# A change to a kernel

A Trainium2 kernel in raw Bass. Each change is traced through the code before it is run; then its result is given, and at the end why.

## The inputs

From the reference program:

~~~python
kernel_name = 'mk_flamingo_gated_d2_seqx_r4_36c070'
~~~

The reference program's inputs, by name, type and shape:

~~~text
x: float32 [8, 256, 512]
ctx_2048: float32 [8, 256, 512]
g_xattn: float32 [2]
g_ffn: float32 [2]
L0_ffn_w_gate_up: float32 [4096, 512]
L0_ffn_w_proj: float32 [512, 2048]
L1_xattn_q_w: float32 [512, 512]
L1_xattn_q_b: float32 [512]
L1_xattn_k_w: float32 [512, 512]
L1_xattn_k_b: float32 [512]
L1_xattn_v_w: float32 [512, 512]
L1_xattn_v_b: float32 [512]
L1_xattn_k_img_w: float32 [512, 512]
L1_xattn_k_img_b: float32 [512]
L1_xattn_v_img_w: float32 [512, 512]
L1_xattn_v_img_b: float32 [512]
L1_xattn_o_w: float32 [512, 512]
L1_xattn_o_b: float32 [512]
L1_xattn_norm_q_w: float32 [512]
L1_xattn_norm_k_w: float32 [512]
L1_xattn_norm_k_img_w: float32 [512]
L1_ffn_w_norm: float32 [512]
L1_ffn_w_gv: float32 [4096, 512]
L1_ffn_w_out: float32 [512, 2048]
~~~

## The kernel

This version passes the check below. Parts that the changes do not touch are left out, as marked.

~~~python
from collections import namedtuple
from contextlib import ExitStack
import concourse.bass as bass
from concourse import mybir
ALU = mybir.AluOpType
ACT = mybir.ActivationFunctionType
F32 = mybir.dt.float32
BF16 = mybir.dt.bfloat16
F16 = mybir.dt.float16
U16T = mybir.dt.uint16
AX_X = mybir.AxisListType.X
P = 128
D = 512
KD = D // P
HID = 2048
KH = HID // P
NB = 8
S = 256
TB = S // P
NT = NB * TB
NH = 16
DH = D // NH
HH = NH // 2
NG = NH // 4
HV = DH + 1
TRI = S + P
SCALE = float(DH) ** -0.5
W_COLS = KD * 2 * HID + KH * D
UP_AT = KD * 2 * HID
W_STEP = W_COLS // NB
UNIT = W_STEP // 3
LN_EPS = 1e-5
MAGIC = 1.5 * 2.0 ** 23
NEG = -1e30
Sems = namedtuple("Sems", """
    ld_cst ld_gc ld_x0 ld_x1 ld_kt0 ld_kt1 ld_rv0 ld_rv1 ld_w00 ld_w01 ld_w02 ld_w1a ld_w1b ld_wk ld_wk2 ld_wv ld_sel ld_wqo ld_kb ld_row ld_wn
# ... lines 37 to 43 stand in the diff
    c_pv c_pvr c_pjq c_qss c_qinv c_qn c_qt c_qtr c_po c_xo c_const c_vb c_vo c_vor c_bias c_xb
    d_st d_line d_hw d_xr d_tq d_q d_sv d_qt d_g d_gu d_sg d_u d_so d_tu d_u16 d_ut d_last d_lasta d_lastv d_y d_res
""".split())
# ... lines 47 to 49 left out
    def up(self):
        self.n += 1
        return self.sem, 1
    def now(self):
        return self.sem, self.n
class Ring:
    def __init__(self, banks, order):
        self.banks, self.order = banks, order
        assert len(order) % len(banks) == 0
        self.index = {o[0]: k for k, o in enumerate(order) if o}
    def bank(self, name):
        return self.banks[self.index[name] % len(self.banks)]
    def freed(self, name, turn):
        k = self.index[name]
        while True:
            k -= len(self.banks)
            if k < 0:
                k += len(self.order)
                turn -= 1
            if self.order[k]:
                _, sem, n, j, late = self.order[k]
                if turn - late in range(NB):
                    return sem, n * (turn - late) + j + 1
                if turn < -1:
                    return sem, 0
class Places:
    def __init__(self, raised):
        self.raised, self.at, self.last = raised, {}, {}
    def put(self, bank, name, batch):
        sem, n, j, _ = self.raised[name]
        self.at[name, batch] = (bank,) + self.last[bank]
        self.last[bank] = (sem, n * batch + j + 1)
    def turn(self, turn, orders):
        for bank, names in zip((4, 5, 6, 7), orders):
            for name in names.split():
                batch = turn - self.raised[name][3]
                if batch in range(NB) and (name, batch) not in self.at:
                    self.put(bank, name, batch)
# ... lines 88 to 108 left out
    return bass.AP(tensor=v.tensor, offset=v.offset, ap=[v.ap[0], (0, 2), v.ap[1]])
# ... lines 110 to 113 left out
def build(nc, x, ctx, ctxT, gates, w0, w1, wkv, wqo, vec, wnorm, wqk, cols, cst, masks, selq, selc, out):
    with ExitStack() as stack:
        def sb(name, shape, dt):
            return stack.enter_context(nc.sbuf_tensor(name, shape, dt))
        X = sb("X", [P, NT * D], F32)
        W0 = sb("W0", [P, W_COLS], BF16)
        W1 = sb("W1", [P, W_COLS], BF16)
        ARENA = sb("ARENA", [P, 20416], F32)
        KEEP = [("identf", (P,), F32), ("identb", (P,), BF16), ("ones", (DH,), F32), ("gate", (4,), F32), ("tgate", (4,), F32),
                ("minus_half", (4,), F32), ("abs_sum", (24,), F32), ("scl", (24,), F32), ("wscale", (4,), F32), ("mv", (2, 2), F32),
                ("stats", (2, 6), F32), ("ve", (2,), F32), ("rstd", (2,), F32), ("mean", (2,), F32), ("ss", (3, 8), F32),
                ("sm", (3, 4), F32), ("selc", (4, P), BF16), ("trip", (P,), BF16), ("row", (D,), F32), ("qbias", (D,), BF16), ("cols", (12,), F32),
                ("nqk", (4,), F32), ("mvd", (2, 2), F32), ("statsd", (2, 6), F32), ("rstdd", (2,), F32), ("ri", (2,), F32), ("slope", (2,), F32),
                ("shift", (2,), F32), ("smd", (4, 2), F32), ("sv", (2, 2), F32), ("warm", (2,), F32), ("wmax", (16,), F32), ("hs", (4,), F32), ("yv", (2,), F32), ("yi", (2,), F32), ("um", (2, 4), F32), ("so", (2, 2), F32)]
        keep, kept = views(ARENA, KEEP)
# ... lines 129 to 133 left out
        bufA = area(rest, [("wkv", (2, KD * D), F32), ("xn", (TB, D), F32), ("QT", (2 * KD, S), F32), ("KT", (2 * KD, S), F32),
                           ("RV", (2 * TB, D), F32), ("PT", (8, TRI), F32), ("OT", (KD, S), F32), ("tmp", (TB, D), F32), ("kv", (2, D), F32),
                           ("block", (P,), BF16), ("maskS", (4, P), BF16), ("maskT", (4, P), BF16), ("selq", (2, P), BF16), ("count", (2, DH), F32),
                           ("NM", (TB, NH), F32), ("MHL", (2 * TB, P), BF16), ("MTA", (2, S), BF16), ("rec", (TB, NH), F32)])
        w1f = W1[:, :].bitcast(F32)
        scrA = area(w1f, [("raw0", (3, UNIT), F32), ("raw1", (2, UNIT), F32), ("a", (4, UNIT), BF16), ("sg", (4, UNIT), BF16),
                          ("s", (3, UNIT), BF16), ("t", (UNIT,), BF16), ("m", (UNIT,), BF16),
                          ("SS", (2, S), F32)])
        pre = area(W0[:, :].bitcast(F32), [("cst", (2 * P,), F32), ("masks", (8 * P,), F32), ("selq", (2 * P,), F32), ("selc", (4 * P,), F32)])
        below, CT = rest[:, 0:rest.free_size() - KD * S], rest[:, rest.free_size() - KD * S:].rearrange("p (k s) -> p k s", k=KD)
        bufB = area(below, [("wqo", (2, KD * D), F32), ("xn", (TB, D), F32), ("XT", (4, KD * S), F16), ("SG", (2, D), F32), ("h", (3, D), F32),
# ... lines 145 to 147 left out
        w0f = W0[:, :].bitcast(F32)
        bufW = area(w0f, [("K", (TB, D), F32), ("KT", (2 * KD, S), F32), ("QT", (2 * KD, S), F32), ("V", (TB, D), F32),
                          ("u", (TB, HID), F32), ("planes", (2 * KD, S), U16T), ("wqk", (D,), F32)])
        bufW.update({n + "16": v for n, v in area(w0f, [("K", (TB, 2 * D), U16T), ("KT", (2 * KD, 2 * S), U16T), ("QT", (2 * KD, 2 * S), U16T)]).items()})
# ... lines 152 to 154 left out
        bufC = area(below, [("wqo", (2, KD * D), F32), ("F", (TB, D), F32), ("xn", (TB, D), F32), ("PT", (8, 2 * S), F32), ("OT", (KD, S), F32),
                            ("UT", (KH * P,), BF16), ("U16", (HID,), BF16), ("q16", (TB, D), BF16), ("QQ", (TB, D), BF16), ("SG", (2, D), F32),
                            ("h", (TB, D), F32), ("K0", (TB, D), F32), ("sq", (D,), BF16), ("NM", (TB, NH), F32)])
        bufC.update(area(bufC["K0"].rearrange("p a b -> p (a b)"), [("wn", (D,), F32), ("rec", (S,), F32), ("MT", (S,), BF16),
                                                                          ("MHL", (TB, P), BF16)]))
        bufC.update({n + "16": v for n, v in area(below, [("wqo", (2, KD * D), F32), ("F", (TB, 2 * D), U16T), ("xn", (TB, 2 * D), U16T)]).items()})
        CT16 = CT.rearrange("p k s -> p (k s)").bitcast(U16T).rearrange("p (k s) -> p k s", k=KD)
# ... lines 162 to 167 stand in the diff
        by_bank = (2, 3, 0, 1)
        def scores_of(first):
            return [(f"sc{g}", s.a_scr, 4, g, late) for g in (first, first + 1)]
# ... lines 171 to 187 stand in the diff
        for j in range(8):
            raised[f"g{j}"], raised[f"v{j}"] = (s.d_sg, 8, j, 3), (s.d_u, 8, j, 3)
        for g in range(NG):
# ... lines 191 to 215 left out
        for turn in range(3, NB):
# ... lines 217 to 255 left out
        def half(n):
# ... lines 257 to 259 left out
        def sync_program(sp):
# ... lines 261 to 275 left out
            def load_w0(n):
                if n < 3 * NB:
                    sp.wait_ge(s.a_sg, max(0, n - 2))
                    sp.dma_start(scrA["raw0"][:, n % 3, :], w0[:, n * UNIT:(n + 1) * UNIT]
                                 ).then_inc((s.ld_w00, s.ld_w01, s.ld_w02)[n % 3], 16)
            def load_w1(n):
                if n < 3 * NB:
                    sp.wait_ge(s.a_abs, max(0, n - 1))
                    sp.dma_start(scrA["raw1"][:, n % 2, :], w1[:, n * UNIT:(n + 1) * UNIT]).then_inc((s.ld_w1a, s.ld_w1b)[n % 2], 16)
            def store_kv(b, i):
                n = 4 * b + i
                if i < TB:
                    sp.wait_ge(s.a_kb, TB * b + i + 1)
                else:
                    sp.wait_ge(s.a_kvr, n + 1)
                sp.dma_start(kv_store[b, i // 2, i % 2, :, :], staged(b, i)).then_inc((s.st_kv0, s.st_kv1)[n % 2], 16)
            load_keys(0)
            sp.dma_start(bufA["wkv"][:, 0, 0:2 * D], wkv[:, 0:2 * D]).then_inc(s.ld_wk, 16)
            sp.dma_start(keep["row"], vec[:, 0:D]).then_inc(s.ld_kb, 16)
            sp.dma_start(bufA["wkv"][:, 0, 2 * D:KD * D], wkv[:, 2 * D:KD * D]).then_inc(s.ld_wk2, 16)
# ... lines 296 to 300 left out
            sp.dma_start(bufA["wkv"][:, 1, :], wkv[:, KD * D:2 * KD * D]).then_inc(s.ld_wv, 16)
# ... lines 302 to 343 left out
            sp.wait_ge(s.a_kv, 4 * NB)
            sp.dma_start(bufB["wqo"].rearrange("p a b -> p (a b)"), wqo).then_inc(s.ld_wqo, 16)
            sp.wait_ge(s.a_ot, 3 * NB)
            sp.wait_ge(s.a_abs, 3 * NB)
# ... lines 348 to 350 left out
            for n in range(3 * NB):
# ... lines 352 to 359 left out
                sp.dma_start(bufB["raw"][:, n % 2, :], w1[:, n * UNIT:(n + 1) * UNIT]).then_inc((s.ld_w1a, s.ld_w1b)[n % 2], 16)
# ... lines 361 to 364 left out
            def turn_planes(src, done):
                sp.dma_start_transpose(bufW["planes"].rearrange("p a b -> p (a b)").rearrange("p (n s) -> p n s", s=P),
                                       src.rearrange("p a b -> p (a b)")).then_inc(done, 16)
# ... lines 368 to 401 left out
            def store_halves(d, t):
                sp.wait_ge(s.st_out1, 16 * d)
                for n in range(2):
                    sp.wait_ge(s.d_res, TB * d + t + n + 1)
                    sp.dma_start(out[d * TB + t, :, half(n)], xt_of(d, t)[:, half(n)]).then_inc(s.st_out1, 16)
# ... lines 407 to 453 left out
        def tensor_program(pe):
# ... lines 455 to 458 left out
            def part(v, j):
                return v[j * DH:(j + 1) * DH]
            def a_mask(to, mask):
                for m in range(4):
                    for j in range(4):
                        one = part(keep["identb"], j)[:, j * DH:(j + 1) * DH]
                        pe.matmul(strip(to[j], m), part(mask, j)[:, m, :], doubled(one), start=(m == 0), stop=False, skip_group_check=True)
            def a_scores(b, g):
                QT, KT = (bufA[n][:, b % 2 * KD + g, :] for n in ("QT", "KT"))
                pe.wait_ge(s.a_xtr, 2 * b + 2)
                pe.wait_ge((s.ld_kt0, s.ld_kt1)[b % 2], 16 * (b // 2 + 1))
                if (b, g) == (0, 0):
# ... lines 471 to 476 stand in the diff
                for t in range(TB):
                    for j in range(4):
                        mm = pe.matmul(banks[j][:, t * P:t * P + (t + 1) * P], part(QT, j)[:, t * P:(t + 1) * P], part(KT, j)[:, 0:(t + 1) * P],
                                       start=False, stop=(t == 1), skip_group_check=True)
                mm.then_inc(s.a_sc, 1)
            def a_max_turn(turn, b, half):
                pe.wait_ge(*ringA[0].freed(f"mt{half}", turn))
                pe.wait_ge(s.a_mhl, 2 * b + half + 1)
                bank = as16(banks[0], BF16)
                for t in range(TB):
                    mm = pe.transpose(bank[:, t * P:(t + 1) * P], bufA["MHL"][:, 2 * half + t, :], keep["identb"])
                mm.then_inc(s.a_mt, 1)
            def a_probs(b, g):
                QT, KT = (bufA[n][:, b % 2 * KD + g, :] for n in ("QT", "KT"))
                SEL, MT = bufA["selq"][:, g % 2, :], bufA["MTA"][:, g // 2, :]
                pe.wait_ge(s.a_mtr, 2 * b + g // 2 + 1)
                if (b, g) == (0, 0):
# ... lines 494 to 499 stand in the diff
                a_mask(banks[4:8], bufA["maskT"])
                for kb in range(TB):
                    at, q0 = kb * S, kb * P
                    for j in range(4):
                        pe.matmul(banks[4 + j][:, at:at + S - q0], part(KT, j)[:, q0:q0 + P], part(QT, j)[:, q0:S], start=False, stop=False,
                                  skip_group_check=True)
                for kb in range(TB):
                    at, q0 = kb * S, kb * P
                    for j in by_bank:
                        mm = pe.matmul(banks[4 + j][:, at:at + S - q0], part(SEL, j), part(MT, j)[:, q0:S], start=False, stop=True,
                                       skip_group_check=True)
                        if kb == 1:
                            mm.then_inc(s.a_st, 1)
            def a_weigh(turn, b, half):
                RV = bufA["RV"][:, b % 2 * TB:(b % 2 + 1) * TB, :]
                pv = banks[4]
                pe.wait_ge(*ringA[4].freed(f"pv{half}", turn))
                pe.wait_ge((s.ld_rv0, s.ld_rv1)[b % 2], 16 * (b // 2 + 1))
                pe.wait_ge(s.a_ex, 16 * b + 8 * half + 8)
                for n in range(2):
                    for kb in range(TB):
                        at, q0 = kb * S, kb * P
                        for j in range(4):
                            c = (2 * half + n) * P + j * DH
                            mm = pe.matmul(part(pv, j)[:, n * S + q0:(n + 1) * S], RV[:, kb, c:c + DH], bufA["PT"][:, 4 * n + j, at:at + S - q0],
                                           start=(kb == 0), stop=(kb == 1), skip_group_check=True)
                mm.then_inc(s.a_pv, 1)
            def a_sum(turn, b, half):
                total = banks[5]
                pe.wait_ge(s.a_ex, 16 * b + 8 * half + 8)
                pe.wait_ge(*ringA[5].freed(f"sum{half}", turn))
                for n in range(2):
                    for kb in range(TB):
                        at, q0 = kb * S, kb * P
                        for j in range(4):
                            mm = pe.matmul(part(total, j)[:, q0:S], bufA["count"][:, n, :], bufA["PT"][:, 4 * n + j, at:at + S - q0],
                                           start=(kb == 0 and n == 0), stop=(kb == 1 and n == 1), skip_group_check=True)
                mm.then_inc(s.a_sum, 1)
            def a_turn_sums(turn, b):
                if b < NB - 1:
                    pe.wait_ge(*ringA[1].freed("ot2", turn))
                pe.wait_ge(s.a_sumr, 2 * b + 2)
                turned(banks[1 if b < NB - 1 else 5], [scrA["SS"][:, half, t * P:(t + 1) * P] for half in range(2) for t in range(TB)],
                       keep["identf"]).then_inc(s.a_ot, 1)
            def a_turn_out(turn, b):
                pe.wait_ge(s.a_pvr, 2 * b + 2)
                for t in range(TB):
                    pe.wait_ge(*ringA[6 + t].freed(f"ot{t}", turn))
                    turned(banks[6 + t], [bufA["OT"][:, g, t * P:(t + 1) * P] for g in range(NG)], keep["identf"]).then_inc(s.a_ot, 1)
            def a_turn_x(turn, f):
                for t in range(TB):
                    pe.wait_ge(*ringA[6 + t].freed(f"xt{t}", turn))
                    pe.wait_ge(s.a_xn, 2 * f + t + 1)
                    turned(banks[6 + t], [bufA["xn"][:, t, k * P:(k + 1) * P] for k in range(KD)], keep["identf"]).then_inc(s.a_xt, 1)
            def a_project(turn, b, i, ks=range(KD)):
                what, t = i // TB, i % TB
                at = bank_of_kv(b, i)
                bank = banks[at]
                W = bufA["wkv"][:, what, :].rearrange("p (k d) -> p k d", k=KD)
                pe.wait_ge((s.ld_wk, s.ld_wv)[what], 16)
                pe.wait_ge((s.ld_kt0, s.ld_kt1)[b % 2], 16 * (b // 2 + 1))
                if at != 5 and ks[0] == 0:
                    pe.wait_ge(*ringA[at].freed("kv0" if (b, i) == (NB - 1, 3) else f"kv{i}", turn))
                for k in ks:
                    if not what and k == 2:
                        pe.wait_ge(s.ld_wk2, 16)
# ... lines 566 to 577 stand in the diff
                    to = banks[6 + t]
                    pe.wait_ge(*((s.a_ex, 16 * (NB - 2) + 14) if t else (s.a_kvr, 4 * NB - 1)))
                    pe.wait_ge(s.b_xn, t + 1)
                    turned(to, [bufB["xn"][:, t, k * P:(k + 1) * P] for k in range(KD)], keep["identf"]).then_inc(s.b_xt, 1)
            def b_gate_up(b, p, parts=(0, 1), sides=(0, 1)):
                q, first = 8 * b + p, 2 * ((p + 1) % 2)
                if p == 0:
                    pe.wait_ge(*((s.b_x, 16 * b) if b else (s.b_xl, 2)))
                if q == 0:
                    pe.wait_ge(s.a_r, 16)
                    pe.wait_ge(s.a_scr, 4 * NB)
# ... lines 589 to 592 left out
                for part_ in parts:
                    bank, col, done = banks[first + part_], part_ * HID + 2 * p * P, (s.b_g, s.b_gu)[part_]
                    for i in sides:
                        for k in range(KD):
                            at = k * 2 * HID + col + i * P
                            pe.matmul(bank[:, i * S:(i + 1) * S], W0[:, at:at + P], xt_half(b, 0)[:, k, :], start=(k == 0), stop=False)
                            mm = pe.matmul(bank[:, i * S:(i + 1) * S], W0[:, at:at + P], xt_half(b, 1)[:, k, :], start=False, stop=(k == KD - 1))
                    if i:
                        mm.then_inc(done, 1)
            def m_weights():
                pe.wait_ge(s.m_in, 1)
                pe.wait_ge(s.a_abs, 3 * NB)
                pe.wait_ge(s.a_mtr, 2 * NB)
                for j in range(4):
                    pe.matmul(part(banks[0], j)[:, 0:P], keep["ones"], diag, start=True, stop=True, skip_group_check=True)
                for j in range(4):
                    mm = pe.matmul(part(banks[0], j)[:, P:P + 24], keep["ones"], keep["abs_sum"], start=True, stop=True, skip_group_check=True)
                mm.then_inc(s.m_tot, 1)
            pe.wait_ge(s.const, 1)
            for n in range(10):
                pe.matmul(banks[7], bufA["MHL"][:, 0, :], bufA["MHL"].rearrange("p a b -> p (a b)"), start=True, stop=True)
            a_project(0, 0, 0)
# ... lines 615 to 621 stand in the diff
                if not end:
                    a_project(turn, b, 2)
                a_scores(b, 0)
# ... lines 625 to 630 stand in the diff
                if not end:
                    a_project(turn, b, 3, (2, 3))
                if not front:
# ... lines 634 to 647 stand in the diff
                    a_project(turn, b, 3)
                a_probs(b, 1)
                a_scores(b, 2)
# ... lines 651 to 656 stand in the diff
                    a_turn_x(turn, f)
# ... lines 658 to 666 stand in the diff
                    a_project(turn, f, 1)
                else:
                    m_weights()
                    b_gate_up(0, 0, (1,), (0,))
                a_probs(b, 3)
            def b_project(b, p):
                q = 8 * b + p
                if b == 0:
                    pe.wait_ge(s.a_r, 2 * NB + p + 1)
                pe.wait_ge(s.b_hl, q + 1)
                for t in range(TB):
                    if p == 0:
                        pe.wait_ge(*((s.b_xy, 2 * b - 1 + t) if b else (s.a_otr, 3 * NB - 1 + t)))
                    for i in range(2):
                        m = 2 * p + i
                        for what in range(2):
                            mm = pe.matmul(banks[6 + t], hx(q, what)[:, i * S + t * P:i * S + (t + 1) * P], W0[:, UP_AT + m * D:UP_AT + (m + 1) * D],
# ... lines 684 to 693 left out
            def c_product(name, f, src, t, w, ks=range(KD)):
                to, sem, value = bank_c(name, f)
                pe.wait_ge(sem, value)
                for k in ks:
                    mm = pe.matmul(to, src[:, k, t * P:(t + 1) * P], WQ[w][:, k, :], start=(k == 0), stop=(w == "o" and k == KD - 1))
                if w == "q" and ks[-1] == KD - 1:
                    pe.wait_ge(s.c_bias, 1)
                    mm = pe.matmul(to, keep["trip"], keep["qbias"], start=False, stop=True)
# ... lines 702 to 721 left out
            def c_turn(name, f, src, made, n, done):
                for k in range(2):
# ... lines 724 to 726 left out
                    turned(to, [src[:, t, c * P:(c + 1) * P] for c in (2 * k, 2 * k + 1) for t in range(TB)], keep["identf"]).then_inc(done, 1)
# ... lines 728 to 731 left out
            def c_turn_x(f):
                src = bufC["xn"] if f else bufC["F"]
                for t in range(TB):
# ... lines 735 to 737 left out
                    turned(to, [src[:, t, k * P:(k + 1) * P] for k in range(KD)], keep["identf"]).then_inc(s.c_xt, 1)
            def c_scores(b, g):
                QT, KT = (bufW[n][:, b % 2 * KD + g, :] for n in ("QT", "KT"))
# ... lines 741 to 758 left out
            def c_probs(b, g):
                QT, KT = (bufW[n][:, b % 2 * KD + g, :] for n in ("QT", "KT"))
# ... lines 761 to 971 left out
        def scalar_program(act):
            def copy(to, src):
                return act.activation(to, src, ACT.Copy)
            act.wait_ge(s.ld_gc, 32)
            act.activation(keep["tgate"], keep["gate"], ACT.Tanh).then_inc(s.gate, 1)
            def a_signs(b, u):
                n = 3 * b + u
                raw = scrA["raw0"][:, n % 3, :]
                act.wait_ge((s.ld_w00, s.ld_w01, s.ld_w02)[n % 3], 16 * (n // 3 + 1))
                act.wait_ge(s.a_r, max(0, n - 3))
# ... lines 982 to 992 stand in the diff
                    act.wait_ge((s.st_kv0, s.st_kv1)[n % 2], 16 * (n // 2))
                act.wait_ge(s.a_kv, n + 1)
                copy(staged(b, i), banks[bank_of_kv(b, i)]).then_inc(s.a_kvr, 1)
            def a_probs(b, g):
                for k, j in enumerate(by_bank):
# ... lines 998 to 1000 left out
                    act.activation(bufA["PT"][:, h % 8, :], banks[4 + j][:, 0:TRI], ACT.Exp, scale=SCALE).then_inc(s.a_ex, 1)
            def a_weighed(b, half):
                act.wait_ge(s.a_ot, 3 * b)
                act.wait_ge(s.a_pv, 2 * b + half + 1)
                copy(bufA["OT"][:, 2 * half:2 * half + 2, :], banks[4].rearrange("p (a b) -> p a b", a=2)).then_inc(s.a_pvr, 1)
            def a_summed(b, half):
                act.wait_ge(s.a_ot, 3 * b)
                act.wait_ge(s.a_sum, 2 * b + half + 1)
                copy(scrA["SS"][:, half, :], banks[5][:, 0:S]).then_inc(s.a_sumr, 1)
            def a_queries(f, t):
                act.wait_ge(s.a_st, max(0, 16 * (f - 1)))
                act.wait_ge(s.a_xt, 2 * f + t + 1)
                copy(bufA["QT"][:, f % 2 * KD:(f % 2 + 1) * KD, t * P:(t + 1) * P], banks[6 + t].rearrange("p (a b) -> p a b", a=KD)
                     ).then_inc(s.a_xtr, 1)
            def a_abs_sum(b, u):
                n = 3 * b + u
                raw = scrA["raw1"][:, n % 2, :]
                act.wait_ge((s.ld_w1a, s.ld_w1b)[n % 2], 16 * (n // 2 + 1))
                act.activation(raw, raw, ACT.Abs, accum_out=keep["abs_sum"][:, n:n + 1]).then_inc(s.a_abs, 1)
# ... lines 1020 to 1030 left out
            a_signs(0, 0)
            a_queries(0, 0)
            a_queries(0, 1)
# ... lines 1034 to 1077 stand in the diff
                    a_projected(f, 1)
                a_probs(b, 3)
                if not end:
# ... lines 1081 to 1163 left out
            def c_turn_q(f):
# ... lines 1165 to 1168 left out
                for c in range(KD):
                    act.wait_ge(s.c_qt, 2 * f + c // 2 + 1)
                    act.activation(bufW["QT"][:, f % 2 * KD + c, :], bank_c(f"tq{c // 2}", f)[0][:, c % 2 * S:(c % 2 + 1) * S], ACT.Copy,
                                   scale=keep["nqk"][:, c:c + 1]).then_inc(s.c_qtr, 1)
            def c_probs(b, g):
                for j in (0, 2):
# ... lines 1175 to 1177 left out
                    act.activation(bufC["PT"][:, h % 8:h % 8 + 2, :], bank[:, j:j + 2, :], ACT.Exp, scale=SCALE).then_inc(s.c_ex, 1)
# ... lines 1179 to 1186 left out
            def d_gate(d, j):
# ... lines 1188 to 1191 left out
                act.activation(bufC["SG"][:, n % 2, :], bank_c(f"g{j}", d)[0], ACT.Silu, scale=keep["sv"][:, d % 2, t:t + 1]).then_inc(s.d_sg, 1)
            def d_round_u(d, t, n):
                half = bufW["u"][:, t, n * 1024:(n + 1) * 1024]
                act.wait_ge(s.d_so, 2 * d + t + 1)
                act.activation(half, half, ACT.Copy, bias=MAGIC, scale=keep["ss"][:, t, 5:6]).then_inc(s.d_tu, 1)
# ... lines 1197 to 1332 left out
        def vector_program(v):
# ... lines 1334 to 1344 left out
            def stats(f, made, d=""):
# ... lines 1346 to 1353 left out
                v.tensor_scalar(keep["ve" + d], keep["mv" + d][:, :, 1], LN_EPS, None, ALU.add).then_inc(made, 1)
            def normed(f, t, xn, d=""):
                return v.tensor_scalar(xn[:, t, :], xt_of(f, t), keep["mv" + d][:, t, 0:1], keep["rstd" + d][:, t:t + 1],
                                       ALU.subtract, ALU.mult)
            def a_scores(b, g):
                NM = bufA["NM"][:, :, 8 * (g // 2):8 * (g // 2) + 8].rearrange("p t (j n) -> p t j n", n=2)
                v.wait_ge(s.a_sc, 4 * b + g + 1)
                for t in range(TB):
                    got = v.tensor_reduce(NM[:, t, :, g % 2], bank[:, 0:4, t * P:t * P + (t + 1) * P], AX_X, ALU.max, negate=True)
                got.then_inc(s.a_scr, 1)
            def a_max_parts(b, half):
                nm = bufA["NM"][:, :, 8 * half:8 * half + 8].rearrange("p t (j n) -> p t j n", n=2)
                hi, lo = (bufA["MHL"][:, 2 * half:2 * half + 2, :].rearrange("p t (j c) -> p t j c", c=DH)[:, :, :, 2 * n:2 * n + 2]
                          for n in range(2))
                v.wait_ge(s.a_scr, 4 * b + 2 * half + 2)
                v.wait_ge(s.a_mt, max(0, 2 * (b - 1) + half + 1))
# ... lines 1370 to 1372 left out
            def a_max_rows(b, half):
                v.wait_ge(s.a_st, max(0, 16 * (b - 1) + 8 * half + 8))
                v.wait_ge(s.a_mt, 2 * b + half + 1)
                v.tensor_copy(bufA["MTA"][:, half, :], as16(banks[0], BF16)[:, 0:S]).then_inc(s.a_mtr, 1)
            def a_reciprocals(b):
                v.wait_ge(s.a_ot, 3 * b + 1)
                for t in range(TB):
                    sums = banks[5 if b == NB - 1 else 1].rearrange("p (a t j c) -> p a t j c", a=2, t=TB, c=DH)[:, :, t, :, 0:2]
                    got = v.reciprocal(bufA["rec"][:, t, :].rearrange("p (a n j) -> p a n j", a=2, n=2), sums.rearrange("p a j n -> p a n j"))
                got.then_inc(s.a_otr, 1)
            def a_divide(b):
# ... lines 1384 to 1387 left out
                for t in range(TB):
                    r = bufA["rec"][:, t, :]
                    r = bass.AP(tensor=r.tensor, offset=r.offset, ap=[r.ap[0], r.ap[1], (0, DH)])
                    v.wait_ge(s.a_ot, 3 * b + t + 2)
                    v.wait_ge(s.a_xo, max(0, 2 * (b - 1) + t + 1))
                    v.tensor_tensor(bufA["tmp"][:, t, :].rearrange("p (h c) -> p h c", c=DH),
                                    banks[6 + t].rearrange("p (h c) -> p h c", c=DH), r, ALU.mult).then_inc(s.a_otr, 1)
            def a_add_out(b):
                v.wait_ge(s.a_otr, 3 * b + 3)
                for t in range(TB):
                    v.scalar_tensor_tensor(out=xt_of(b, t), in0=bufA["tmp"][:, t, :], scalar=keep["tgate"][:, 0:1], in1=xt_of(b, t),
                                           op0=ALU.mult, op1=ALU.add).then_inc(s.a_xo, 1)
            def a_distance(b, u):
# ... lines 1401 to 1410 stand in the diff
                v.tensor_tensor(t, size, t, ALU.add).then_inc(*own.up())
            def a_ternary(b, u):
                n = 3 * b + u
                sign, t, m = scrA["sg"][:, n % 4, :], scrA["t"], scrA["m"]
                v.wait_ge(*own.now())
                v.tensor_tensor(t, t, m, ALU.mult).then_inc(*own.up())
# ... lines 1417 to 1426 stand in the diff
                v.wait_ge(*own.now())
                v.tensor_tensor(left, row, hi, ALU.subtract).then_inc(*own.up())
                v.wait_ge(*own.now())
                v.tensor_copy(part, left).then_inc(*own.up())
                v.wait_ge(*own.now())
                v.tensor_tensor(left, left, part, ALU.subtract).then_inc(*own.up())
                v.tensor_copy(hi[DH:2 * DH, :], part[DH:2 * DH, :]).then_inc(*own.up())
                v.wait_ge(*own.now())
                v.tensor_copy(hi[2 * DH:3 * DH, :], left[2 * DH:3 * DH, :]).then_inc(s.c_bias, 1)
            def b_turn_first():
                for t in range(TB):
                    part = slice(t * P, (t + 1) * P)
                    v.wait_ge(s.b_xh, t + 1)
                    v.tensor_tensor(xt_half(0, 1)[:, :, part], banks[6 + t].rearrange("p (k s) -> p k s", k=KD), xt_half(0, 0)[:, :, part],
# ... lines 1441 to 1446 left out
            def m_largest():
                v.wait_ge(*own.now())
                v.tensor_reduce(hs[:, 2:3], keep["wmax"], AX_X, ALU.max).then_inc(*own.up())
# ... lines 1450 to 1453 left out
            for turn in range(NB + 1):
                f, b, e, last = turn, turn - 1, turn - 2, turn - 3
                front, back, end = f < NB, b >= 0, e >= 0
                late = turn in (1, NB)
                if back:
                    a_scores(b, 0)
                    if not front:
                        v.wait_ge(s.a_xt, 2 * NB)
                        v.wait_ge(s.b_rstd, 1)
# ... lines 1463 to 1466 left out
                    if not late:
# ... lines 1468 to 1479 left out
                if turn == 0:
# ... lines 1481 to 1483 left out
                    v.tensor_copy(bufA["block"], pre["cst"][:, P:2 * P]).then_inc(s.const, 1)
                if back and not late:
                    a_max_rows(b, 0)
                if front:
                    v.wait_ge(s.a_xt, 2 * f)
                    v.wait_ge(s.a_rstd, f + 1)
                    for t in range(TB):
                        normed(f, t, bufA["xn"]).then_inc(s.a_xn, 1)
                if turn == 0:
# ... lines 1493 to 1499 left out
                    v.tensor_copy(bufA["selq"].rearrange("p a b -> p (a b)"), pre["selq"]).then_inc(s.const, 1)
# ... lines 1501 to 1529 left out
            v.tensor_reduce(hs[:, 2:3], banks[0][:, 0:P], AX_X, ALU.max).then_inc(*own.up())
# ... lines 1531 to 1554 left out
            v.reciprocal(sc[:, 2:4], keep["ve"]).then_inc(s.m_scl, 1)
# ... lines 1556 to 1573 left out
            def b_fold(b):
                acc = bufB["acc"][:, b % 2, :]
                v.wait_ge(s.b_acc, 7 * (b + 1))
                v.tensor_tensor(acc[:, 0:S], acc[:, 0:S], acc[:, S:2 * S], ALU.add).then_inc(s.b_fold, 1)
            def b_mean(b):
                sums = bank_c("bs", b)[0][:, 0:4].rearrange("p (t n) -> p t n", n=2)[:, :, 0]
                v.wait_ge(s.b_ss, b + 1)
                v.tensor_scalar(keep["yv"], sums, 1.0 / HID, hs[:, 1:2], ALU.mult, ALU.add).then_inc(s.b_me, 1)
# ... lines 1582 to 1586 left out
            def b_ternary(b, u):
# ... lines 1588 to 1594 left out
                v.tensor_tensor(W1[:, at:at + UNIT], bufB["pos"], bufB["neg"], ALU.subtract).then_inc(s.b_w1, 1)
# ... lines 1596 to 1610 left out
            def c_max_rows(b):
                v.wait_ge(s.c_st, 16 * b)
                v.wait_ge(s.c_mt, b + 1)
                v.tensor_copy(bufC["MT"], as16(bank_c("mt", b)[0], BF16)[:, 0:S]).then_inc(s.c_mtr, 1)
# ... lines 1615 to 1630 left out
            def c_weigh(b, g):
# ... lines 1632 to 1635 left out
                v.reciprocal(bufC["rec"], to[:, S:2 * S]).then_inc(*own.up())
                v.wait_ge(*own.now())
                v.tensor_tensor(bufC["OT"][:, g, :], to[:, 0:S], bufC["rec"], ALU.mult).then_inc(s.c_pvr, 1)
# ... lines 1639 to 1704 left out
            def d_largest(d, j):
                t, n = j // 4, j % 4
                apart = (d, t) == (NB - 1, 1) and n > 1
                if n % 2 or apart:
                    first, m = (n, n - 1) if apart else (n - 1, n // 2)
                    v.wait_ge(s.d_u, 8 * d + j + 1)
                    v.tensor_reduce(keep["um"][:, t, m:m + 1], bufW["u"][:, t, first * D:(n + 1) * D], AX_X, ALU.max, apply_absolute_value=True).then_inc(*own.up())
            def d_scale_u(d, t):
# ... lines 1713 to 1715 left out
                v.tensor_reduce(am, keep["um"][:, t, 0:parts], AX_X, ALU.max).then_inc(*own.up())
# ... lines 1717 to 1728 left out
            def d_half_integers(d, t):
                first = bufW["u"][:, t, 0:1024]
                v.wait_ge(s.d_so, 2 * d + t + 1)
                v.tensor_scalar(first, first, ss[:, t, 5:6], MAGIC, ALU.mult, ALU.add).then_inc(*own.up())
# ... lines 1733 to 1763 left out
            def bias_rows(b):
# ... lines 1765 to 1773 left out
                if b == 3:
# ... lines 1775 to 1778 left out
                    v.wait_ge(s.a_kb, TB * NB)
                    v.tensor_scalar(keep["row"], bufB["row"], keep["tgate"][:, 1:2], None, ALU.mult).then_inc(s.c_bias, 1)
            for b in range(NB):
                f, last = b + 1, b == NB - 1
                for p in range(8):
# ... lines 1784 to 1803 left out
                    if p == 2 and not last:
                        v.wait_ge(s.b_xt, 2)
                        v.wait_ge(s.b_rstd, f + 1)
# ... lines 1807 to 1987 left out
        def pool_program(pool):
            def inverse_root(to, src, n):
                return pool.tensor_tensor(to, src, keep["minus_half"][:, 0:n], ALU.pow)
            pool.wait_ge(s.const, 1)
            def a_add_bias(b, t):
                kv = staged(b, t)
# ... lines 1994 to 2004 stand in the diff
                pool.wait_ge(*own.now())
                pool.tensor_scalar(keep["yi"], keep["yi"], keep["tgate"][:, 2:3], None, ALU.mult).then_inc(s.b_inv, 1)
            def c_rstd(f):
                pool.wait_ge(s.c_ve, f + 1)
                inverse_root(keep["rstd"], keep["ve"], TB).then_inc(s.c_rstd, 1)
# ... lines 2010 to 2014 left out
            def root_of_mean(to, total, n):
                pool.tensor_scalar(to, total, 1.0 / D, 1e-6, ALU.mult, ALU.add).then_inc(*own.up())
                pool.wait_ge(*own.now())
                return inverse_root(to, to, n)
            def d_line(c):
                mean, var = keep["mvd"][:, :, 0], keep["mvd"][:, :, 1]
# ... lines 2021 to 2026 left out
                inverse_root(r, r, TB).then_inc(*own.up())
# ... lines 2028 to 2032 left out
                pool.tensor_tensor(shift, mean, slope, ALU.mult).then_inc(*own.up())
# ... lines 2034 to 2038 left out
                inverse_root(ri, ri, TB).then_inc(*own.up())
# ... lines 2040 to 2045 left out
            def c_queries_root(f, t):
                pool.wait_ge(s.c_qss, 2 * f + t + 1)
                pool.wait_ge(s.c_qn, max(0, 2 * (f - 1) + t + 1))
                root_of_mean(keep["sm"][:, 2, t:t + 1], keep["ss"][:, 2, t:t + 1], 1).then_inc(s.c_qinv, 1)
            own = Own(s.pool_own)
            for b in range(NB):
                if b == 0:
                    pool.wait_ge(s.b_ve, 1)
                    inverse_root(keep["rstd"], keep["ve"], TB).then_inc(s.b_rstd, 1)
                else:
                    b_inverse(b - 1)
                if b + 1 < NB:
                    pool.wait_ge(s.b_ve, b + 2)
                    inverse_root(keep["rstd"], keep["ve"], TB).then_inc(s.b_rstd, 1)
            c_rstd(0)
            c_keys_root(0)
# ... lines 2062 to 2084 left out
        with nc.Block() as block:
            block.sync(sync_program)
            block.gpsimd(pool_program)
            block.scalar(scalar_program)
            block.tensor(tensor_program)
            block.vector(vector_program)
def arrays_of(inputs):
# ... lines 2092 to 2097 left out
    block = (r[:, None] // 64 == r[None, :] // 64).astype(np.float32)
    mask_s = np.where(r[None, :] > r[:, None], NEG, 0.0).astype(np.float32)
    strips = [np.tile(m.T.reshape(4, DH, P).transpose(1, 0, 2), (4, 1, 1)).reshape(P, 4 * P) for m in (mask_s, mask_s.T)]
# ... lines 2101 to 2141 left out
~~~

## The check

Each version is built for the chip and then run in the instruction-level simulator with its race detector on. The run must end, and the outputs must be finite and agree with the reference within bounds. A version can fail by a data race, a semaphore race, a deadlock, NaN or inf, wrong values, a read of memory that it has not written, or a refusal by the build. The simulator fills memory that was never written with NaN and refuses most reads of bytes that still belong to an earlier tile. The race detector takes semaphore waits and drains, with what follows from them, as order. Queue order serves between TensorE's matmuls and transposes, except in the row-tile case below; on another engine it does not order a compute instruction's write after an earlier compute instruction's read, whatever the distance. It also counts as data races, when nothing orders them, two engines on one PSUM bank and 32-partition quadrant, reads included; two matmuls from different row tiles of one tiling mode into one bank and quadrant; and two Pool instructions in which different Q7 cores both read or both write the same 16 partitions, the cores being counted from each operand's start partition. A wait on an engine's compute instruction covers its earlier compute instructions. Most reads of SBUF or PSUM bytes last written under another tensor's name are refused, padding included.

## Change 1, to the kernel above

~~~diff
--- before.py
+++ after.py
@@ -37,7 +37,7 @@
 ld_k0 ld_k1 ld_v0 ld_v1 st_kv0 st_kv1 st_out0 st_out1
     own pool_own const gate m_in m_tot m_scl
     a_ve a_rstd a_xn a_xt a_xtr a_sc a_scr a_mhl a_mt a_mtr a_st a_ex a_pv a_pvr a_sum a_sumr a_ot a_otr a_xo
-    a_kb a_ab a_sg a_gs a_s a_r a_abs a_kv a_kvr
+    a_kb a_ab a_sg a_gs a_s a_cl st_s0 st_s1 ld_s0 ld_s1 ld_s2 a_r a_abs a_kv a_kvr
     b_ve b_rstd b_xn b_xt b_xh b_xl b_x b_g b_gu b_sg b_h b_sq b_acc b_fold b_ss b_me b_inv b_hh b_hl b_pr b_xy b_neg b_w1
     c_ve c_rstd c_xn c_xt c_xtr c_kss c_kinv c_kn c_kt c_ktr c_sc c_scr c_mhl c_mt c_mtr c_st c_ex
     c_ks c_kd c_qs c_qd c_xs c_xd c_row ld_nq
@@ -162,6 +162,7 @@
         diag = scrA["raw0"][:, 0, 0:P]
         bank = stack.enter_context(nc.psum_tensor("bank", [P, 8, 512], F32))
         banks = [bank[:, n, :] for n in range(8)]
+        sum_store = nc.dram_tensor("sum_store", (3, P, UNIT // 4), BF16, kind="Internal").ap()
         kv_store = nc.dram_tensor("kv_store", (NB, 2, TB, P, D), F32, kind="Internal").ap()
         s = Sems(*[stack.enter_context(nc.semaphore("s_" + name)) for name in Sems._fields])
         late = 1
@@ -171,17 +172,19 @@
         def probs_of(j, first):
             return [(f"pr{g}", s.a_ex, 16, 4 * g + by_bank.index(j), late) for g in (first, first + 1)]
         kv = [[(f"kv{i}", s.a_kvr, 4, i, late * (i // 2))] for i in range(4)]
-        gs = [("gs0", s.a_s, 3, 0, 0), ("gs1", s.a_s, 3, 1, late), ("gs2", s.a_s, 3, 2, late)]
         ringA = [Ring([banks[0]], scores_of(0) + [("mt0", s.a_mtr, 2, 0, late)] + scores_of(2) + [("mt1", s.a_mtr, 2, 1, late)]),
                  Ring([banks[1]], scores_of(0) + [("ot2", s.a_otr, 3, 0, 2)] + kv[0] + scores_of(2) + kv[1]),
-                 Ring([banks[2]], scores_of(0) + gs[1:3] + scores_of(2) + gs[0:1]),
-                 Ring([banks[3]], scores_of(0) + gs[1:3] + scores_of(2) + gs[0:1]),
+                 Ring([banks[2]], scores_of(0) + scores_of(2)),
+                 Ring([banks[3]], scores_of(0) + scores_of(2)),
                  Ring([banks[4]], [("pv1", s.a_pvr, 2, 1, 2)] + probs_of(0, 0) + [("pv0", s.a_pvr, 2, 0, late)] + probs_of(0, 2)),
                  Ring([banks[5]], [("sum1", s.a_sumr, 2, 1, 2)] + probs_of(1, 0) + [("sum0", s.a_sumr, 2, 0, late)] + probs_of(1, 2)),
                  Ring([banks[6]], kv[2] + probs_of(2, 0) + [("ot0", s.a_otr, 3, 1, 2), ("xt0", s.a_xtr, 2, 0, 0)] + probs_of(2, 2)),
                  Ring([banks[7]], kv[3] + probs_of(3, 0) + [("ot1", s.a_otr, 3, 2, 2), ("xt1", s.a_xtr, 2, 1, 0)] + probs_of(3, 2))]
         def staged(b, i):
             return bufA["tmp"][:, i, :] if 4 * b + i < TB else bufA["kv"][:, i % 2, :]
+        sums = keep["qbias"].rearrange("p (a n) -> p a n", a=2)
+        def sums_of(n):
+            return banks[2 if n in (0, 2) else 5][:, S:2 * S]
         def bank_of_kv(b, i):
             return {(0, 1): 5, (NB - 1, 3): 1}.get((b, i), (1, 1, 6, 7)[i])
         raised = {"mt": (s.c_mtr, 1, 0, 1)}
@@ -471,6 +474,8 @@
                     pe.wait_ge(s.const, 3)
                 if (b, g) == (NB - 1, 2):
                     pe.wait_ge(s.a_kvr, 4 * NB)
+                if b == 0 and g in (0, 2):
+                    pe.wait_ge(s.a_s, g + 1)
                 for j in range(4):
                     pe.wait_ge(*(ringA[j].freed(f"sc{g}", b + 1) if (b, g, j) != (0, 0, 1) else (s.a_kvr, 1)))
                 a_mask(banks[0:4], bufA["maskS"])
@@ -494,6 +499,8 @@
                     pe.wait_ge(s.a_kvr, 2)
                 if (b, g) == (NB - 1, 0):
                     pe.wait_ge(s.b_xl, 2)
+                if g % 2 == 0:
+                    pe.wait_ge(s.a_s, min(3 * b + (4 if g else 3 if b else 2), 3 * NB))
                 for j in range(4):
                     if (b, g, j) != (NB - 1, 0, 3):
                         pe.wait_ge(*ringA[4 + j].freed(f"pr{g}", b + 1))
@@ -566,12 +573,17 @@
                     mm = pe.matmul(bank, bufA["KT"][:, b % 2 * KD + k, t * P:(t + 1) * P], W[:, k, :], start=(k == 0), stop=(k == KD - 1))
                 if ks[-1] == KD - 1:
                     mm.then_inc(s.a_kv, 1)
-            def a_group_sum(turn, b, u):
-                n, first = 3 * b + u, 2
+            def a_group_sum(b, u):
+                n = 3 * b + u
                 pe.wait_ge(s.a_ab, n + 1)
-                for half in range(2):
-                    pe.wait_ge(*ringA[first + half].freed(f"gs{u}", turn))
-                    mm = pe.matmul(banks[first + half], bufA["block"], scrA["a"][:, n % 4, half * D:(half + 1) * D], start=True, stop=True)
+                pe.wait_ge(s.a_s, n)
+                if n == 1:
+                    pe.wait_ge(s.a_kvr, 2)
+                if n == 2:
+                    pe.wait_ge(s.a_scr, 2)
+                for c in range(4):
+                    mm = pe.matmul(part(sums_of(n), c), bufA["block"][:, P // 2 - DH // 2:P // 2 + DH // 2],
+                                   scrA["a"][:, n % 4, c * S:(c + 1) * S], start=True, stop=True, skip_group_check=True)
                 mm.then_inc(s.a_gs, 1)
             def b_turn_first():
                 for t in range(TB):
@@ -615,7 +627,7 @@
             a_project(0, 0, 1)
             pe.wait_ge(s.const, 2)
             a_turn_x(0, 0)
-            a_group_sum(0, 0, 0)
+            a_group_sum(0, 0)
             for turn in range(1, NB + 1):
                 f, b, e = turn, turn - 1, turn - 2
                 front, end = f < NB, e >= 0
@@ -625,6 +637,7 @@
                 if end:
                     a_project(turn, b, 2)
                     a_weigh(turn, e, 1)
+                    a_group_sum(b, 1)
                 else:
                     a_project(turn, b, 3, (0, 1))
                 a_scores(b, 1)
@@ -634,14 +647,17 @@
                     b_turn_first()
                 if end:
                     a_sum(turn, e, 1)
+                    a_group_sum(b, 2)
+                else:
+                    a_group_sum(b, 1)
                 if end and front:
                     a_project(turn, b, 3)
-                a_group_sum(turn, b, 1)
                 a_max_turn(turn, b, 0)
                 if end:
                     a_turn_sums(turn, e)
                 a_probs(b, 0)
-                a_group_sum(turn, b, 2)
+                if not end:
+                    a_group_sum(b, 2)
                 if front:
                     a_project(turn, f, 0)
                 else:
@@ -651,6 +667,8 @@
                 if end:
                     a_turn_out(turn, e)
                 a_weigh(turn, b, 0)
+                if front:
+                    a_group_sum(f, 0)
                 a_scores(b, 3)
                 a_sum(turn, b, 0)
                 if front:
@@ -658,9 +676,7 @@
                 else:
                     b_gate_up(0, 0, (0,), (0,))
                 a_max_turn(turn, b, 1)
-                if front:
-                    a_group_sum(turn, f, 0)
-                else:
+                if not front:
                     b_gate_up(0, 0, (0,), (1,))
                 a_probs(b, 2)
                 if front:
@@ -982,11 +998,24 @@
                 act.activation(scrA["a"][:, n % 4, :], raw, ACT.Abs).then_inc(s.a_ab, 1)
                 act.activation(scrA["sg"][:, n % 4, :], raw, ACT.Sign).then_inc(s.a_sg, 1)
             def a_group_mean(b, u):
-                n, first = 3 * b + u, 2
+                n = 3 * b + u
                 act.wait_ge(s.a_r, max(0, n - 2))
                 act.wait_ge(s.a_gs, n + 1)
-                act.activation(scrA["s"][:, n % 3, :].rearrange("p (a b) -> p a b", a=2), bank[:, first:first + 2, :], ACT.Copy,
-                               scale=1.0 / 64).then_inc(s.a_s, 1)
+                act.wait_ge((s.st_s0, s.st_s1)[n % 2], 16 * (n // 2))
+                act.wait_ge(s.a_r, max(0, n - 1))
+                act.activation(sums[:, n % 2, :], sums_of(n), ACT.Copy, scale=1.0 / 64).then_inc(s.a_s, 1)
+            def a_put_sums(b, u):
+                n = 3 * b + u
+                act.wait_ge(s.a_cl, n + 1)
+                act.dma_start(sum_store[n % 3, :, :], sums[:, n % 2, :]).then_inc((s.st_s0, s.st_s1)[n % 2], 16)
+            def a_spread_sums(b, u):
+                n = 3 * b + u
+                act.wait_ge((s.st_s0, s.st_s1)[n % 2], 16 * (n // 2 + 1))
+                for g in range(2):
+                    src = sum_store[n % 3, g * DH // 2, :]
+                    src = bass.AP(tensor=src.tensor, offset=src.offset, ap=[(0, 64), (DH * S, 4), (1, S)])
+                    act.dma_start(scrA["s"][g * 64:(g + 1) * 64, n % 3, :].rearrange("p (c n) -> p c n", c=4), src
+                                  ).then_inc((s.ld_s0, s.ld_s1, s.ld_s2)[n % 3], 16)
             def a_projected(b, i):
                 n = 4 * b + i
                 if n >= 2 * TB:
@@ -1034,44 +1063,65 @@
             a_projected(0, 1)
             a_group_mean(0, 0)
             a_signs(0, 1)
+            a_put_sums(0, 0)
             for turn in range(1, NB + 1):
                 f, b, e = turn, turn - 1, turn - 2
                 front, end = f < NB, e >= 0
                 a_signs(b, 2)
+                if not end:
+                    a_spread_sums(b, 0)
                 if end:
                     a_abs_sum(b, 0)
                 a_projected(b, 2)
                 if end:
                     a_weighed(e, 1)
+                    a_group_mean(b, 1)
                     if not front:
                         b_turn_first()
                     a_summed(e, 1)
+                    a_put_sums(b, 1)
+                    a_group_mean(b, 2)
                 if front and end:
                     a_signs(f, 0)
+                if end:
+                    a_spread_sums(b, 1)
+                    a_put_sums(b, 2)
                 if front:
                     a_projected(b, 3)
-                a_group_mean(b, 1)
+                if not end:
+                    a_group_mean(b, 1)
                 a_probs(b, 0)
                 if not end:
+                    a_put_sums(b, 1)
                     a_signs(f, 0)
-                a_group_mean(b, 2)
+                    a_spread_sums(b, 1)
+                    a_group_mean(b, 2)
                 if end:
+                    a_spread_sums(b, 2)
                     a_abs_sum(b, 1)
                 if front:
                     a_projected(f, 0)
                 else:
                     a_projected(b, 3)
+                if not end:
+                    a_put_sums(b, 2)
                 a_probs(b, 1)
                 a_abs_sum(b, 2 if end else 0)
+                if not end:
+                    a_spread_sums(b, 2)
                 a_weighed(b, 0)
+                if front:
+                    a_group_mean(f, 0)
                 if front:
                     a_signs(f, 1)
                 a_summed(b, 0)
                 if front:
                     a_queries(f, 0)
                     a_queries(f, 1)
-                    a_group_mean(f, 0)
+                    a_put_sums(f, 0)
                 a_probs(b, 2)
+                if front:
+                    a_spread_sums(f, 0)
                 if not end:
                     a_abs_sum(b, 1)
                 if front:
@@ -1401,10 +1451,10 @@
                 n = 3 * b + u
                 size, mean = scrA["a"][:, n % 4, :], scrA["s"][:, n % 3, :]
                 t, m = scrA["t"], scrA["m"]
-                v.wait_ge(s.a_s, n + 1)
+                v.wait_ge((s.ld_s0, s.ld_s1, s.ld_s2)[n % 3], 32 * (n // 3 + 1))
+                if n < 16:
+                    v.tensor_reduce(keep["wmax"][:, n:n + 1], sums[:, n % 2, :], AX_X, ALU.max).then_inc(*own.up())
                 v.wait_ge(s.a_r, n)
-                v.tensor_scalar(mean, mean, 1e-8, None, ALU.max).then_inc(*own.up())
-                v.wait_ge(*own.now())
                 v.tensor_tensor(t, mean, size, ALU.subtract).then_inc(*own.up())
                 v.wait_ge(*own.now())
                 v.tensor_tensor(m, size, t, ALU.is_gt).then_inc(*own.up())
@@ -1417,10 +1467,6 @@
                 v.wait_ge(*own.now())
                 v.wait_ge(s.a_sg, n + 1)
                 v.tensor_tensor(W0[:, n * UNIT:(n + 1) * UNIT], t, sign, ALU.mult).then_inc(s.a_r, 1)
-                if n < 16:
-                    v.wait_ge(s.a_r, n + 1)
-                    v.tensor_reduce(keep["wmax"][:, n:n + 1], W0[:, n * UNIT:(n + 1) * UNIT], AX_X, ALU.max, apply_absolute_value=True
-                                    ).then_inc(*own.up())
             def split_row(row, left, part):
                 hi = keep["qbias"]
                 v.tensor_copy(hi, row).then_inc(*own.up())
@@ -1994,11 +2040,26 @@
                 pool.wait_ge(s.ld_kb, 16)
                 pool.wait_ge(s.a_kvr, 4 * b + t + 1)
                 pool.tensor_tensor(kv, kv, keep["row"], ALU.add).then_inc(s.a_kb, 1)
-            for f in range(NB):
-                pool.wait_ge(s.a_ve, f + 1)
-                inverse_root(keep["rstd"], keep["ve"], TB).then_inc(s.a_rstd, 1)
-                a_add_bias(f, 0)
-                a_add_bias(f, 1)
+            def a_least(b, u):
+                n = 3 * b + u
+                mean = sums[:, n % 2, :]
+                pool.wait_ge(s.a_s, n + 1)
+                pool.tensor_scalar(mean, mean, 1e-8, None, ALU.max).then_inc(s.a_cl, 1)
+            for turn in range(NB + 1):
+                f, b = turn, turn - 1
+                if f < NB:
+                    pool.wait_ge(s.a_ve, f + 1)
+                    inverse_root(keep["rstd"], keep["ve"], TB).then_inc(s.a_rstd, 1)
+                if b >= 0:
+                    a_least(b, 1)
+                    a_least(b, 2)
+                if f < NB:
+                    a_add_bias(f, 0)
+                    if b >= 0:
+                        a_least(f, 0)
+                    a_add_bias(f, 1)
+                    if b < 0:
+                        a_least(f, 0)
             def b_inverse(b):
                 pool.wait_ge(s.b_me, b + 1)
                 inverse_root(keep["yi"], keep["yv"], TB).then_inc(*own.up())
~~~

### Trace

1. Hunks in order.
- Semaphores: adds a_cl, st_s0/1, ld_s0/1/2.
- Allocation: adds DRAM `sum_store` (3, 128, 256) BF16.
- Rings: drops the gs entries from banks 2 and 3; adds `sums` over keep["qbias"] and `sums_of(n)`, columns 256:512 of bank 2 (n = 0, 2) or bank 5 (the rest).
- PE a_scores and a_probs: a_s waits added.
- PE a_group_sum: four 32-column matmuls into one bank, with new waits; its calls move.
- ACT: a_group_mean writes sums; a_put_sums and a_spread_sums add DMAs.
- VectorE: a_distance waits on ld_s and takes wmax from sums; the old clamp and wmax over W0 go.
- Pool: a_least clamps sums; the loop is recast.

2. Shapes. W_COLS = 16384 + 8192 = 24576, W_STEP = 3072, UNIT = 1024, UNIT // 4 = 256 = S. qbias holds 512 BF16, so (2, 256) fits exactly. block[:, 48:80] gives 16 columns of group 0 and 16 of group 1, so strip c holds column chunk c: rows 32c..32c+15 for group 0, the next 16 for group 1. The spread starts at row 16g with `ap=[(0, 64), (DH * S, 4), (1, S)]`, reading rows 32c + 16g. That is the right row, broadcast to 64 partitions. The layout is consistent.

3. DMA semaphores. Is the reuse of st_s and ld_s safe? Put(n+2) follows a_cl, which follows group_mean(n+2), which waits `16 * (n // 2)` on the same st_s; so put(n) has landed in full. ld_s takes 32 per trip from two DMAs, and the wait is for the full 32*(n//3+1). Spread(n+3) follows group_mean(n+3), which waits a_r ≥ n+2, so VectorE has passed its wait for n. The same a_r wait protects sum_store slot n%3 and scrA["s"] slot n%3. sums slot n%2 is rewritten after a_r ≥ n-1, covering VectorE's reduce of n-2, and after the store of n-2. These all have an ordering line.

4. wmax. Each partition now takes a maximum of group means, where it took the maximum of abs(W0). The printed t + size and mask make W0 the mean with a sign, up to rounding, and the cross-partition maximum is taken later through ones × diag in bank 0. Apart from rounding, the global value stays the same.

5. Pool. a_least uses one operand at partitions 0..127 in and out, so each core stays on its own partitions. It is followed by put, which waits a_cl ≥ n+1. In turn f, a_add_bias(f, 0) needs a_projected(f, 0), which ACT issues before a_group_mean(f, 0); a_least(f, 0) then needs only a_s. No cycle shows there.

6. PSUM, turn 1, units 0 to 2. n = 0 is in bank 2, and a_scores(0, 0) waits a_s ≥ 1. n = 1 is in bank 5 after a_kvr ≥ 2, and a_probs(0, 0) waits a_s ≥ 2. n = 2 is in bank 2 after a_scr ≥ 2, and a_scores(0, 2) waits a_s ≥ 3. Each of these is guarded before its bank is next used.

7. Turn 1, unit n = 3 (f = 1, u = 0), bank 5. PE order: a_weigh(0, 0), a_group_sum(1, 0), a_scores(0, 3), a_sum(0, 0). a_weigh waits a_ex ≥ 8, so the exponentials of g = 0 and 1 have finished reading bank 5 before the group sum writes it. ACT order: a_weighed(0, 0), a_group_mean(1, 0), a_signs(1, 1), a_summed(0, 0). The group mean reads `banks[5][:, S:2*S]` over all four quadrants.

Question: is a_sum(0, 0), which writes `part(total, j)[:, q0:S]` in bank 5 over all four quadrants, held until that read is done? Its waits are a_ex ≥ 8 and ringA[5].freed("sum0", 1). The entry before sum0 is pr1, giving a_ex, 16*0 + 4 + 3 + 1 = 8 (by_bank.index(1) = 3). Neither mentions a_s.

a_scores(0, 3) lies between: it waits on `ringA[j].freed("sc3", 1)`, the entry before being sc2, so a_scr ≥ 3. That is VectorE finishing the scores of g = 2, which does not depend on the group mean of n = 3 in any printed line. The added a_s wait in a_scores is for `b == 0 and g in (0, 2)`, not g = 3. a_probs(0, 2) waits a_s ≥ 4, but it is issued after a_sum. So no printed line orders PE's write and ACT's read of bank 5. The Trainium skill's PSUM page says bank × quadrant is what counts; disjoint columns still collide.

8. Turn 2 (b = 1, e = 0), n = 4 and 5, both bank 5. PE: a_weigh(0, 1), a_group_sum(1, 1), a_scores(1, 1), a_sum(0, 1), a_group_sum(1, 2). ACT: a_group_mean(1, 1), a_summed(0, 1), a_put_sums(1, 1), a_group_mean(1, 2).

a_sum(0, 1) waits a_ex ≥ 16 and freed("sum1", 2), whose preceding entry is pr3: a_ex ≥ 16 again. ACT's read for n = 4 is not waited for. Then a_group_sum(1, 2) waits a_ab ≥ 6 and `pe.wait_ge(s.a_s, n)` with n = 5. a_s reaches 5 at group_mean(1, 1), which ACT issues before a_summed(0, 1). So the matmuls of n = 5 may write bank 5 while ACT copies `banks[5][:, 0:S]` into SS. No a_sumr wait stands between a_sum and a_group_sum. This is a second place, repeated in every turn from 2 on, in the last turn (8) too.

9. Accumulation bits. start=True in a_group_sum clears bits of bank 5 per quadrant, but a_sum is a whole group with its own start and stop, and no group is open across either call. The values survive in that respect; the fault is the unordered access.

10. Weighing. The earliest fault is in turn 1, going by the printed lines alone: a_sum(0, 0) on PE against a_group_mean(1, 0) on ACT in bank 5, same quadrants. The PE/ACT pair a_group_sum(b, 2) against a_summed(e, 1) follows from turn 2. Neither has a semaphore path in the printed lines, and the detector counts lack of order, whatever the timing. Vector lines left out could help if an a_scr increment sat behind a_s of the same unit; nothing printed suggests that. The forecast is a PSUM bank conflict reported as a data race.

Verdict before the run: it fails with a data race (chance of passing: 6 in 100).

### Result

The version failed with a data race.

~~~text
PsumBankConflict: PSUM bank conflict (core 0): Activation READ(bank) and the earlier PE WRITE(bank) both use PSUM bank 5, partitions 0-31, and nothing orders them: the earlier instruction is PE instruction #411 and engine Activation is only synchronized with PE instructions through #374.
Prior Instruction I-4191 :  PE Matmult out=[dt.float32@bank_set+2688:[[4096, 32], [1, 128]]] in=[dt.float32@ARENA_set+14696:[[20416, 128], [1, 128]], dt.float32@ARENA_set+19784:[[20416, 128], [1, 32]]] start_tensor_calc=False stop_tensor_calc=True tile_size=(128, 32) tile_position=(0, 0) 
Current Instruction I-1292 : ACT Activation wait:S[s_a_r]>=3 out=[dt.bfloat16@ARENA_set+2448:[[40832, 128], [1, 256]]] in=[dt.float32@bank_set+2816:[[4096, 128], [1, 256]], 0, 0.015625, 0] func=ActivationFunctionType.Copy  update:S[s_a_s]++1
~~~

## Trying a fix

Step 8 found it. PE #411 is the thirteenth matmul of a_sum(0, 1); #374 ends a_group_sum(1, 1). ACT's wait a_r ≥ 3 means n = 4. PE is to wait for a_s before both sums, including step 7's, and for a_sumr before n = 5's matmuls.

~~~diff
--- before.py
+++ after.py
@@ -536,4 +536,5 @@
                 pe.wait_ge(s.a_ex, 16 * b + 8 * half + 8)
                 pe.wait_ge(*ringA[5].freed(f"sum{half}", turn))
+                pe.wait_ge(s.a_s, min(3 * b + 4 + half, 3 * NB))
                 for n in range(2):
                     for kb in range(TB):
@@ -582,4 +583,6 @@
                 if n == 2:
                     pe.wait_ge(s.a_scr, 2)
+                if b and u == 2:
+                    pe.wait_ge(s.a_sumr, 2 * b)
                 for c in range(4):
                     mm = pe.matmul(part(sums_of(n), c), bufA["block"][:, P // 2 - DH // 2:P // 2 + DH // 2],
@@ -671,5 +674,4 @@
                     a_group_sum(f, 0)
                 a_scores(b, 3)
-                a_sum(turn, b, 0)
                 if front:
                     a_turn_x(turn, f)
@@ -679,4 +681,5 @@
                 if not front:
                     b_gate_up(0, 0, (0,), (1,))
+                a_sum(turn, b, 0)
                 a_probs(b, 2)
                 if front:
~~~

Both sums now follow the group mean's read of bank 5, and a_group_sum(b, 2) follows a_summed. The new risk is a deadlock. Moving a_sum(b, 0) next to a_probs(b, 2), which already waits for the same a_s count, keeps a_turn_x and a_max_turn free of the new wait. Left-out Vector order, or a second fault in later turns, could still fail the run. Chance of passing: 77 in 100.

The patched version deadlocked.

~~~text
DeadlockException: Deadlock detected!
simulate(): machine quiescent with 29 timeline(s) still parked — deadlock:
  core 0 I-13615: parked on SemWait { wait: SyncWait { sync_type: semaphore, id: 171, ant_name: Some("s_b_rstd"), wait_mode: sem_ge_imm, wait_value: Some(1), wait_reg: None }, receive_overhead_ns: 7 }
  core 0 I-13616: parked on DeviceAcquire { device: Engine { engine: DVE, component: WAIT_STAGE }, role: OTHER, parts: DeviceParts { mask: 65535, mode: 0 } }
  core 0 I-13618: parked on DeviceAcquire { device: Engine { engine: DVE, component: WAIT_STAGE }, role: OTHER, parts: DeviceParts { mask: 65535, mode: 0 } }
  core 0 I-2050: parked on SemWait { wait: SyncWait { sync_type: semaphore, id: 173, ant_name: Some("s_b_xt"), wait_mode: sem_ge_imm, wait_value: Some(1), wait_reg: None }, receive_overhead_ns: 8 }
[cut]
~~~

### A second try, on top of the first

The first fault is gone: the run now stops in turn 8 on a cycle in change 1 itself, which that race hid. The printed part of the message has Vector parked on b_rstd ≥ 1 and another instruction on b_xt ≥ 1, likely ACT's b_turn_first; the rest is cut. On Pool, the first b_rstd follows the whole recast loop, so also a_least(7, 2), which needs a_s ≥ 24. ACT issues group_mean(7, 2) after b_turn_first; that likely waits for b_xt, which PE raises only after b_xn. Vector's b_xn likely follows its b_rstd wait. The loop without a_least had no such wait. Pool must raise the first b_rstd before the clamps of turn 8, where the last queries' root leaves a place.

~~~diff
--- before.py
+++ after.py
@@ -2054,4 +2054,7 @@
                     pool.wait_ge(s.a_ve, f + 1)
                     inverse_root(keep["rstd"], keep["ve"], TB).then_inc(s.a_rstd, 1)
+                else:
+                    pool.wait_ge(s.b_ve, 1)
+                    inverse_root(keep["rstd"], keep["ve"], TB).then_inc(s.b_rstd, 1)
                 if b >= 0:
                     a_least(b, 1)
@@ -2114,8 +2117,5 @@
             own = Own(s.pool_own)
             for b in range(NB):
-                if b == 0:
-                    pool.wait_ge(s.b_ve, 1)
-                    inverse_root(keep["rstd"], keep["ve"], TB).then_inc(s.b_rstd, 1)
-                else:
+                if b:
                     b_inverse(b - 1)
                 if b + 1 < NB:
~~~

Pool now raises b_rstd after only b_ve, so Vector, PE and ACT can pass b_turn_first and group_mean(7, 2) can feed a_least(7, 2). The count of b_rstd stays the same, and the root still follows Pool's earlier work of turn 7. What remains is the left-out Vector order in turn 8: unit 21 must finish before group_mean(7, 2), and a later race may still be hidden. Chance of passing: 72 in 100.

The patched version passed the check.

The pass confirms that the race and the deadlock of turn 8 are cured; the patched version was not run on a chip. No run tested alone the wait on `a_sumr`, the wait in turn 1, or the move of `a_sum(b, 0)`, whose need would rest on left-out Vector lines. The links through `b_xt` and `b_xn` also rest on left-out lines.

## Why change 1 failed

By the check's rule, any two engines on one bank and quadrant need an order. Before the change, the gs entries in the rings of banks 2 and 3 gave it. The Trainium skill's PSUM page measures such an overlap as `PSUM_COLLISION` with wrong data, so on a chip the mean can be wrong. For the second fault: an in-order engine's wait also holds back later work, so nothing behind it may feed it.

The trace in hindsight. The forecast was right. Step 8 decided it: "ACT's read for n = 4 is not waited for" is the reported pair. Step 10 dropped that pair and ranked turn 1 first: "The earliest fault is in turn 1". The message names turn 2; the printed lines leave the turn 1 pair unordered too, and do not show why it was not reported.

Step 5's "No cycle shows there" looked at turns f only and missed turn 8, where Pool's `a_least(7, 2)` stands ahead of the first `b_rstd`. The first try's run then deadlocked, and raising `b_rstd` earlier let the version pass.

To carry over. When a PSUM result moves into a bank that another group already uses, check that every two accesses by different engines to one bank and quadrant, reads included, are ordered, even at disjoint columns. When work with a wait joins an in-order queue, check that nothing queued behind it is needed to meet that wait.
